# A change to a kernel

A Trainium2 kernel in raw Bass. Each change is traced through the code before it is run; then its result is given, and at the end why.

## The inputs

From the reference program:

~~~python
kernel_name = 'mk_adaln_d4_jaxref_r8_268b33'
~~~

The reference program's inputs, by name, type and shape:

~~~text
L0_attn_x: float32 [4, 1024, 128]
L0_attn_in_proj_w: float32 [128, 512]
L0_attn_conv_w: float32 [256, 4]
L0_attn_conv_b: float32 [256]
L0_attn_x_proj_w: float32 [256, 40]
L0_attn_dt_proj_w: float32 [8, 256]
L0_attn_dt_proj_b: float32 [256]
L0_attn_A_log: float32 [256, 16]
L0_attn_D_param: float32 [256]
L0_attn_out_proj_w: float32 [256, 128]
L0_ffn_controller: float32 [128, 16, 4]
L0_ffn_f1: float32 [128, 16, 4, 64]
L0_ffn_f2: float32 [16, 4, 64, 128]
L0_ffn_bias: float32 [16, 4, 64]
L0_c: float32 [4, 128]
L0_wmod: float32 [128, 768]
L1_attn_Wq: float32 [128, 128]
L1_attn_bq: float32 [128]
L1_attn_Wdown: float32 [128, 32]
L1_attn_bdown: float32 [32]
L1_attn_Wup: float32 [32, 256]
L1_attn_bup: float32 [256]
L1_attn_Wout: float32 [128, 128]
L1_attn_bout: float32 [128]
L1_ffn_Wg: float32 [16, 128]
L1_ffn_bg: float32 [16]
L1_ffn_Wgu: float32 [16, 128, 256]
L1_ffn_bgu: float32 [16, 256]
L1_ffn_Wd: float32 [16, 128, 128]
L1_ffn_bd: float32 [16, 128]
L1_c: float32 [4, 128]
L1_wmod: float32 [128, 768]
L2_attn_Wq: float32 [128, 128]
L2_attn_bq: float32 [128]
L2_attn_Wk: float32 [128, 128]
L2_attn_bk: float32 [128]
L2_attn_Wv: float32 [128, 128]
L2_attn_bv: float32 [128]
L2_attn_Wu: float32 [128, 128]
L2_attn_bu: float32 [128]
L2_attn_Wo: float32 [128, 128]
L2_attn_bo: float32 [128]
L2_attn_scale: float32 [128]
L2_ffn_gate_w: float32 [128, 8]
L2_ffn_w1: float32 [8, 128, 512]
L2_ffn_w2: float32 [8, 512, 128]
L2_c: float32 [4, 128]
L2_wmod: float32 [128, 768]
L3_attn_Wq: float32 [128, 128]
L3_attn_bq: float32 [128]
L3_attn_Wk: float32 [128, 128]
L3_attn_bk: float32 [128]
L3_attn_Wv: float32 [128, 128]
L3_attn_bv: float32 [128]
L3_attn_Wo: float32 [128, 128]
L3_attn_bo: float32 [128]
L3_ffn_ln_g: float32 [128]
L3_ffn_ln_b: float32 [128]
L3_ffn_Wr: float32 [128, 7]
L3_ffn_W1: float32 [7, 128, 512]
L3_ffn_W3: float32 [7, 128, 512]
L3_ffn_W2: float32 [7, 512, 128]
L3_ffn_W1s: float32 [128, 512]
L3_ffn_W3s: float32 [128, 512]
L3_ffn_W2s: float32 [512, 128]
L3_c: float32 [4, 128]
L3_wmod: float32 [128, 768]
~~~

## The kernel

This version passes the check below. Parts that the changes do not touch are left out, as marked.

~~~python
from contextlib import ExitStack
import concourse.bass as bass
from concourse import mybir
from concourse.alu_op_type import AluOpType as ALU
import numpy as np
F32 = mybir.dt.float32
BF16 = mybir.dt.bfloat16
U32 = mybir.dt.uint32
I32 = mybir.dt.int32
ACT = mybir.ActivationFunctionType
AX = mybir.AxisListType
P = 128
BATCH = 4
SEQ = 1024
TOK = BATCH * SEQ
TILE = 512
NT = TOK // TILE
TPB = SEQ // TILE
# ... lines 19 to 22 left out
SA, CA, GA, SB, CB, GB = range(6)
VECS = ([f"bg{e}" for e in range(16)] + [f"bu{e}" for e in range(16)]
# ... lines 25 to 31 left out
    def __init__(self, eng, sem, per_turn=0, turn=0):
        self.eng, self.sem, self.base, self.n = eng, sem, turn * per_turn, 0
# ... lines 34 to 44 left out
        self.nc, self.ins = nc, ins
        self.ctx = ctx
        self.ln_calls = 0
        def sb(name, shape, dt=F32):
            return ctx.enter_context(nc.sbuf_tensor(name, shape, dt))
        self.x_t = sb("x_t", [P, TOK])
        self.h_t = sb("h_t", [P, TOK])
        self.mod = sb("mod", [P, LAYERS, 6, NT])
# ... lines 53 to 56 left out
        self.upper, self.ones = sb("upper", [P, P], BF16), sb("ones", [P, P], BF16)
        self.slot_numbers, self.numbers = sb("slot_numbers", [P, 2, P]), sb("numbers", [P, 3, P])
        self.router_w = {"r1": sb("router_w1", [P, 16]), "r2": sb("router_w2", [P, 8])}
# ... lines 60 to 71 left out
def vec(c, name):
    k = VECS.index(name)
    return c.vecs[:, k:k + 1]
def stage_setup(c):
    nc, ins = c.nc, c.ins
    with ExitStack() as s:
# ... lines 78 to 87 left out
        loaded = s.enter_context(nc.semaphore("setup_loaded"))
# ... lines 89 to 92 left out
        with nc.Block() as block:
            @block.sync
            def _(sp):
# ... lines 96 to 102 left out
                sp.dma_start(c.ones[:, :], ins["ones_bf"]).then_inc(kept, 16)
# ... lines 104 to 135 left out
            def _(dve):
# ... lines 137 to 157 left out
                for l in range(LAYERS):
                    nc.vector.tensor_copy(
# ... lines 160 to 166 stand in the diff
    with ExitStack() as s:
        sq = s.enter_context(nc.sbuf_tensor(f"ln_sq{call}", [P, 2, TILE], F32))
# ... lines 169 to 172 left out
        var_ps = s.enter_context(nc.psum_tensor(f"ln_var_ps{call}", [P, 4, TILE], F32))
        eps_set = s.enter_context(nc.semaphore(f"ln_eps_set{call}"))
# ... lines 175 to 180 stand in the diff
                    if t >= 4:
                        pe.wait_ge(ln["xn"], base + t - 3)
                    nc.tensor.matmul(xc_ps[:, t % 4, :], c.center[:, :], src[:, tile(t)], start=True,
# ... lines 184 to 195 left out
            def _(act):
# ... lines 197 to 203 left out
                for t in range(NT):
# ... lines 205 to 210 left out
                    nc.scalar.activation(lv[:, t % 4, :], lv[:, t % 4, :], ACT.Exp, scale=-0.5).then_inc(ln["rstd"], 1)
            @block.vector
            def _(dve):
                nc.vector.memset(eps[:, :], LN_EPS).then_inc(eps_set, 1)
                for t in range(NT):
# ... lines 216 to 219 left out
                                            ALU.mult).then_inc(ln["xn"], 1)
                    dve.wait_ge(ln["xn"], base + t + 1)
# ... lines 222 to 231 stand in the diff
    with nc.Block() as block:
        @block.gpsimd
        def _(pool):
            first = 0
            for k in range(1, len(given_back) + 1):
                if k == len(given_back) or given_back[k] != given_back[k - 1] + 1:
                    pool.sem_clear(range(given_back[first], given_back[k - 1] + 1))
                    first = k
# ... lines 240 to 249 left out
LIMIT, ALPHA = 7.0, 1.702
def stage_dispatch(c, tag, experts, index, gates, token, prefetch, of_block=None, logits_bias=False, capacity=None,
                   per=None):
    nc, ins = c.nc, c.ins
    E = experts
    NB = token.shape[1]
    PAIRS = 2 * KT
# ... lines 257 to 262 left out
    with ExitStack() as s:
        def sb(name, shape, dt=F32):
            return s.enter_context(nc.sbuf_tensor(f"{tag}_{name}", shape, dt))
        def psum(name, shape):
            return s.enter_context(nc.psum_tensor(f"{tag}_{name}", shape, F32))
        def sem(name):
            return s.enter_context(nc.semaphore(f"{tag}_{name}"))
        wr, number, slot = c.router_w[tag], c.numbers[:, 0, :], c.slot_numbers
        rank = c.numbers[:, 2, P - E:P].unsqueeze(1).to_broadcast(full)
        upper, ones = c.upper, c.ones
# ... lines 273 to 277 left out
        dest, low, high = sb("dest", [P, PAIRS]), sb("low", [P, PAIRS]), sb("high", [P, PAIRS])
# ... lines 279 to 281 left out
        rows = sb("rows", [P, KT, P])
        lg_ps, token_ps = psum("lg_ps", full), psum("token_ps", [P, TILE])
        pre_ps, tot_ps, tr_ps = psum("pre_ps", [P, 2, TILE]), psum("tot_ps", [P, 2, TILE]), psum("tr_ps", [P, 2, TILE])
        (logits, turned, rows_ready, rows_out, step, ex_ready, ex_done, hots_done, counted, dest_ready, low_done,
         high_pool, high_dve, high_act, away, token_done) = (sem(n) for n in (
# ... lines 287 to 294 left out
        with nc.Block() as block:
# ... lines 296 to 338 left out
            def _(act):
# ... lines 340 to 347 left out
                for k, ch in enumerate(BY_ACT):
                    for g in range(ch * CH, (ch + 1) * CH):
                        last = nc.scalar.activation(hot_high[:, g, :], slot[:, 1, 0:NB], ACT.Abs,
# ... lines 351 to 353 left out
                    for g in range(ch * CH, (ch + 1) * CH):
                        last = nc.scalar.activation(hot_high[:, g, :], hot_high[:, g, :], ACT.Relu,
# ... lines 356 to 358 left out
            def _(pool):
                pool.wait_ge(dest_ready, 1)
                for ch in BY_POOL:
                    for g in range(ch * CH, (ch + 1) * CH):
                        last = nc.gpsimd.tensor_scalar(hot_high[:, g, :], slot[:, 1, 0:NB], high[:, g:g + 1],
# ... lines 364 to 366 left out
            def _(dve):
# ... lines 368 to 426 left out
                for n_, ch in enumerate(ORDER):
# ... lines 428 to 432 left out
                    if ch in BY_DVE:
                        for k in range(ch * CH, (ch + 1) * CH):
                            last = ts(hot_high[:, k, :], slot[:, 1, 0:NB], high[:, k:k + 1], number[:, k:k + 1],
# ... lines 436 to 450 left out
def stage_router(c, tag, experts, index, gates, logits_bias=False, capacity=None, per=None, of_block=None):
    nc, ins = c.nc, c.ins
# ... lines 453 to 455 left out
    with ExitStack() as s:
        def sb(name, shape, dt=F32):
            return s.enter_context(nc.sbuf_tensor(f"{tag}_{name}", shape, dt))
        def sem(name):
            return s.enter_context(nc.semaphore(f"{tag}_{name}"))
# ... lines 461 to 473 left out
        loaded, logits, step, ex_ready, ex_done, hots_done, counted = (
            sem(n) for n in ("loaded", "logits", "step", "ex_ready", "ex_done", "hots_done", "counted"))
        hots = sb("hots", [P, 2, KT, E], BF16)
        upper = sb("upper", [P, P], BF16)
        ones = sb("ones", [P, P], BF16)
# ... lines 479 to 485 left out
        if not capacity:
            NB = 2 * KT + E
# ... lines 488 to 595 left out
        first = s.enter_context(nc.sbuf_tensor(f"{tag}_first", [P, 4, P], F32))
# ... lines 597 to 599 left out
        before = 16 * 8 * c.mixtures
# ... lines 601 to 643 left out
def stage_experts(c, tag, E, F, index, of_block, back, clamped):
    nc, ins = c.nc, c.ins
    NB = 2 * KT + E
# ... lines 647 to 649 left out
    with ExitStack() as s:
        def sb(name, shape, dt=F32):
            return s.enter_context(nc.sbuf_tensor(f"{tag}_{name}", shape, dt))
        def sem(name):
            return s.enter_context(nc.semaphore(f"{tag}_{name}"))
# ... lines 655 to 660 left out
        if clamped:
            BIAS = E * (WIDE + P)
# ... lines 663 to 873 left out
def stage_moe2(c):
    tag, E, F, U = "m2", 8, 4, 4
    nc, ins = c.nc, c.ins
    NB = 2 * KT + E
    TURNS = NB // U
    with ExitStack() as s:
        def sb(name, shape, dt=F32):
            return s.enter_context(nc.sbuf_tensor(f"{tag}_{name}", shape, dt))
        def sem(name):
            return s.enter_context(nc.semaphore(f"{tag}_{name}"))
# ... lines 884 to 886 left out
        loaded = sem("loaded")
# ... lines 888 to 965 left out
                def weights(n):
                    e = act.value_load(of_block[0:1, n:n + 1], min_val=0, max_val=E - 1)
                    if n >= 3:
                        act.wait_ge(o_mm, n - 2)
                    nc.scalar.copy(w2s[:, n % 3, :], w2[:, bass.ds(e * (F * P), F * P)]).then_inc(w2_ready, 1)
# ... lines 971 to 982 left out
                def weights(n):
                    e = dve.value_load(of_block[0:1, n:n + 1], min_val=0, max_val=E - 1)
                    if n >= 3:
                        dve.wait_ge(h_mm, n - 2)
                    nc.vector.tensor_copy(w1s[:, n % 3, :], w1[:, bass.ds(e * (F * P), F * P)]).then_inc(w1_ready, 1)
# ... lines 988 to 1019 left out
def stage_moe1(c):
    tag, E, U = "m1", 16, 4
    nc, ins = c.nc, c.ins
    NB = 2 * KT + E
    TURNS = NB // U
    with ExitStack() as s:
        def sb(name, shape, dt=F32):
            return s.enter_context(nc.sbuf_tensor(f"{tag}_{name}", shape, dt))
        def sem(name):
            return s.enter_context(nc.semaphore(f"{tag}_{name}"))
# ... lines 1030 to 1032 left out
        BIAS = E * 3 * P
        bias, part, rest = sb("bias", [P, BIAS // P]), sb("part", [P, 3, BIAS // P], BF16), sb("rest", [P, 2, BIAS // P])
        bias3, ones3 = sb("bias3", [3, BIAS], BF16), sb("ones3", [3, P], BF16)
        parts = nc.dram_tensor(f"{tag}_bias_parts", (3, BIAS), BF16, kind="Internal").ap()
        (loaded, bias_in, bias_step, parts_ready, parts_out, bias3_in) = (sem(n) for n in (
            "loaded", "bias_in", "bias_step", "parts_ready", "parts_out", "bias3_in"))
# ... lines 1039 to 1218 left out
    nc, ins, E, F = c.nc, c.ins, 7, 4
# ... lines 1220 to 1225 left out
        def sb(name, shape, dt=F32):
            return s.enter_context(nc.sbuf_tensor(f"m3_{name}", shape, dt))
        def sem(name):
            return s.enter_context(nc.semaphore(f"m3_{name}"))
# ... lines 1230 to 1436 left out
HEADS, HD = 16, 8
SOFTMAX_SCALE = HD ** -0.5
def stage_head_attention(c):
    nc, ins = c.nc, c.ins
# ... lines 1441 to 1443 left out
        def sb(name, shape, dt=F32):
            return s.enter_context(nc.sbuf_tensor(f"h1_{name}", shape, dt))
        def psum(name, shape):
            return s.enter_context(nc.psum_tensor(f"h1_{name}", shape, F32))
        def sem(name):
            return s.enter_context(nc.semaphore(f"h1_{name}"))
# ... lines 1450 to 1491 left out
                def project(n):
                    u, j = divmod(n, NQ)
                    if j == 0:
                        pe.wait_ge(lat_ready, u + 1)
                    if n >= 2:
                        pe.wait_ge(share2, n - 1)
                    ps, here = qkv_ps[:, n % 2, :, :], lat[:, u % 2, j * P:(j + 1) * P]
                    nc.tensor.matmul(ps[:, 0, :], c.h_t[:, n * P:(n + 1) * P], wq[:, :], start=True, stop=False,
                                     skip_group_check=True)
                    nc.tensor.matmul(ps[:, 0, :], one[:, 0:P], bq[:, :], start=False, stop=True, skip_group_check=True)
                    nc.tensor.matmul(ps[:, 1:3, :], here, wkv[:, :, :], start=False, stop=True,
                                     skip_group_check=True).then_inc(qkv_mm, 1)
# ... lines 1504 to 1537 left out
                def copy(n):
                    act.wait_ge(qkv_mm, n + 1)
                    if n >= 3:
                        act.wait_ge(pool2, n - 2)
                        act.wait_ge(share1, n - 2)
                    nc.scalar.copy(qk[:, n % 3, :, :], qkv_ps[:, n % 2, 0:2, :])
                    nc.scalar.copy(vd[:, n % 3, :, :],
                                   qkv_ps[:, n % 2, 2, :].rearrange("p (g d) -> p d g", d=HD)).then_inc(qkv_ready, 1)
# ... lines 1546 to 1661 left out
def stage_linear_attention(c):
    nc, ins = c.nc, c.ins
    H = 8
    D = P // H
    CH = SEQ // P
    with ExitStack() as s:
        def sb(name, shape, dt=F32):
            return s.enter_context(nc.sbuf_tensor(f"a2_{name}", shape, dt))
        def psum(name, shape):
            return s.enter_context(nc.psum_tensor(f"a2_{name}", shape, F32))
        def sem(name):
            return s.enter_context(nc.semaphore(f"a2_{name}"))
# ... lines 1674 to 1696 left out
        with nc.Block() as block:
# ... lines 1698 to 1705 left out
            def _(pe):
                pe.wait_ge(S["loaded"], 16 * 5)
                with pe.Fori(0, BATCH) as b:
# ... lines 1709 to 1741 left out
                    def output(n):
# ... lines 1743 to 1749 left out
                        for h in range(H):
                            mm = nc.tensor.matmul(out_ps[:, h * D:(h + 1) * D], en[:, n % 2, h, :],
                                                  vn[:, n, h * D:(h + 1) * D], start=(n == 0 and h == 0), stop=(h == H - 1),
                                                  skip_group_check=True)
# ... lines 1754 to 1760 left out
                    def project(u):
                        pe.wait_ge(S["y_ready"], b * 2 + (u + 1))
                        if u:
                            pe.wait_ge(S["z_ready"], b * 2 + u)
                        nc.tensor.matmul(oo_ps[:, :], wo[:, :], y[:, u, :], start=True, stop=True).then_inc(S["o_mm"], 1)
# ... lines 1766 to 1817 left out
            def _(dve):
# ... lines 1819 to 1821 left out
                with dve.Fori(0, BATCH) as b:
                    def tokens(i):
                        dve.wait_ge(S["turned"], b * 4 + (i + 1))
                        dst = (vn, kn)[i // 2][:, (i % 2) * 4:(i % 2) * 4 + 4, :]
                        nc.vector.tensor_copy(dst, tr_ps[:, :].rearrange("p (j t) -> p j t", j=4)).then_inc(S["tok_ready"], 1)
                    for i in range(4):
# ... lines 1828 to 1832 left out
                        dve.wait_ge(S["exp_done"], b * 4 + (i + 1))
# ... lines 1834 to 1846 left out
                    for n in range(CH):
# ... lines 1848 to 1854 left out
                        if n == 0:
                            last = nc.vector.tensor_copy(kvs[:, 0, :], kvm[:, :])
                        else:
                            last = tt(kvs[:, n % 2, :], kvs[:, (n - 1) % 2, :], kvm[:, :], ALU.add)
                        last.then_inc(S["kvs_ready"], 1)
# ... lines 1860 to 1866 left out
                    for u in range(2):
                        t = b * 2 + u
                        dve.wait_ge(S["back"], b * 2 + (u + 1))
                        nc.vector.scalar_tensor_tensor(y[:, u, :], tr_ps[:, :], vec(c, "L2_scale"),
                                                       ut[:, u * TILE:(u + 1) * TILE], ALU.mult,
                                                       ALU.mult).then_inc(S["y_ready"], 1)
                        dve.wait_ge(S["o_mm"], b * 2 + (u + 1))
                        ts(z[:, u, :], oo_ps[:, :], vec(c, "L2_bo"), c.mod[:, 2, GA, bass.ds(t, 1)], ALU.add,
                           ALU.mult).then_inc(S["z_ready"], 1)
                        dve.wait_ge(S["z_ready"], b * 2 + (u + 1))
                        tt(c.x_t[:, bass.ts(t, TILE)], c.x_t[:, bass.ts(t, TILE)], z[:, u, :],
                           ALU.add).then_inc(S["x_ready"], 1)
                    dve.wait_ge(S["x_ready"], b * 2 + 2)
def layout_linear_attention(a, d, bf):
    d["a2_w"] = np.stack([a[f"L2_attn_W{n}"].T for n in "vuqk"], 1)
    d["a2_wo"] = a["L2_attn_Wo"].T
    d["a2_tri"] = np.triu(np.ones((P, P), np.float32))
# ... lines 1884 to 1886 left out
HG = 4
GROUPS = BATCH * HEADS // HG
# ... lines 1889 to 1903 stand in the diff
    nc, ins = c.nc, c.ins
    W = 64
    QT = SEQ // P
    STEPS = GROUPS * QT
    UNITS = GROUPS * 2
    AHEAD = 12
    BUFS_QK = 4
    with ExitStack() as s:
        def sb(name, shape, dt=F32):
            return s.enter_context(nc.sbuf_tensor(f"L3a_{name}", shape, dt))
        def psum(name, shape):
# ... lines 1915 to 1929 stand in the diff
        o_sb = sb("o_sb", [P, 2, TILE])
        od, y, z = sb("od", [P, 2, 2, TILE]), sb("y", [P, TILE]), sb("z", [P, TILE])
# ... lines 1932 to 1948 stand in the diff
        rec_at = {32 * (n // 2 + 1) + 20 + 4 * (n % 2): n for n in range(2 * BATCH - 2)}
# ... lines 1950 to 1976 stand in the diff
                                 o_sb[:, j % 2, :]).then_inc(stored[j % 2], 16)
                def load_weighed(n):
                    b, u = n // 2, n % 2
                    sp.wait_ge(stored[u], 16 * HG * (b + 1))
                    if b:
                        sp.wait_ge(y_ready, n - 1)
                    rows = weighed[b * HG * P:(b + 1) * HG * P, u * TILE:(u + 1) * TILE].rearrange(
                        "(h r) t -> h r t", r=32)
                    for k in range(2):
# ... lines 1986 to 2027 stand in the diff
                    if n:
                        pool.wait_ge(o_mm, n)
                    nc.gpsimd.tensor_tensor(y[:, :], od[:, n % 2, 0, :], od[:, n % 2, 1, :], ALU.mult).then_inc(y_ready, 1)
                def added(n):
                    at = slice(n * TILE, (n + 1) * TILE)
                    pool.wait_ge(z_ready, n + 1)
                    nc.gpsimd.tensor_tensor(c.x_t[:, at], c.x_t[:, at], z[:, :], ALU.add).then_inc(x_ready, 1)
                rest(0)
                for i in range(8):
                    if i + 1 < 8:
                        rest(i + 1)
                    rest_of_rest(i)
                for k in range(STEPS):
                    if k - 1 in qk_at:
                        rest(qk_at[k - 1])
                    if k - 2 in qk_at:
                        rest_of_rest(qk_at[k - 2])
# ... lines 2045 to 2054 left out
            def _(pe):
                issued = {"qk": 0, "v": 0, "o": 0}
                def pj_free(kind):
                    for reader, before in ((f_ready, "qk"), (va_ready, "v"), (z_ready, "o")):
                        if issued[before]:
                            pe.wait_ge(reader, issued[before])
                    issued[kind] += 1
                def project(i):
                    b, u, x = i // 4, i // 2 % 2, i % 2
                    at = (b * TPB + u) * TILE
                    pj_free("qk")
                    nc.tensor.matmul(pj[:, :], w[:, x, :], c.h_t[:, at:at + TILE], start=True, stop=True).then_inc(qk_mm, 1)
                def values(n):
                    b, shift, u = n // 4, n // 2 % 2 == 0, n % 2
                    pj_free("v")
                    for j in range(4):
# ... lines 2071 to 2073 left out
                        mm = nc.tensor.matmul(pj[cut:, j * P:(j + 1) * P], c.h_t[:, start:start + P - cut], w[:, 2, :],
                                              start=True, stop=True)
                    mm.then_inc(v_mm, 1)
                def out(n):
                    pj_free("o")
                    pe.wait_ge(y_ready, n + 1)
                    nc.tensor.matmul(pj[:, :], w[:, 3, :], y[:, :], start=True, stop=True).then_inc(o_mm, 1)
                def keys(m, blk):
                    first = m * P + blk * W - W
                    return slice(max(first, 0), first + P)
                def maximum(k):
                    g, m = divmod(k, QT)
                    u = g % BUFS_QK
                    if m == 0:
                        pe.wait_ge(loaded[u], LOADS * (g // BUFS_QK + 1))
                    if k >= 2:
                        pe.wait_ge(mx_done, k - 1)
                    nc.tensor.matmul(mx_ps[:, k % 2, :], c.ident_bf[:, :], masks[:, 0 if m else 1, :], start=True,
                                     stop=False, skip_group_check=True)
# ... lines 2093 to 2101 stand in the diff
                    pe.wait_ge(mx_done, 4 * j + 4)
                    if j:
                        pe.wait_ge(neg_parts, j)
                    nc.tensor.transpose(tr_ps[0:16, :], neg[:, j % 2, :, :].rearrange("p h q -> p (h q)"),
                                        c.ident[:, :]).then_inc(neg_turned, 1)
                def score(k):
                    g, m = divmod(k, QT)
                    u = g % BUFS_QK
# ... lines 2110 to 2125 stand in the diff
                    b, hg = divmod(g, HG)
                    j = k // 4
                    pe.wait_ge(exp_done, k + 1)
                    if k % 32 == 0:
                        pe.wait_ge(va_ready, 4 * (b + 1))
                    if k % 4 == 0 and j >= 2:
                        pe.wait_ge(acc_out, j - 1)
                    for blk in range(2):
                        for h in range(HG):
                            col, at = (blk * HG + h) * W, k % 4 * P + blk * W
                            mm = nc.tensor.matmul(acc[32 * h:32 * h + 2 * HD, j % 2, at:at + W],
# ... lines 2137 to 2149 stand in the diff
                for k in range(AHEAD):
                    maximum(k)
                    if k % 4 == 2 and k > 4:
                        turn(k // 4 - 1)
                for k in range(WARM):
# ... lines 2155 to 2165 stand in the diff
                        project(qk_at[k])
                    if k in v_at:
                        values(v_at[k])
# ... lines 2169 to 2171 left out
                out(2 * BATCH - 2)
                out(2 * BATCH - 1)
            @block.scalar
# ... lines 2175 to 2194 stand in the diff
                    src = pj[:, :].rearrange("p (j h d) -> p j h d", j=4, h=HEADS)
                    if shift and u == 0:
                        nc.scalar.copy(dst[W:, 0, :, :], src[W:, 0, :, :])
                        nc.scalar.copy(dst[:, 1:, :, :], src[:, 1:, :, :]).then_inc(va_ready, 1)
                    else:
                        nc.scalar.copy(dst, src).then_inc(va_ready, 1)
                def reciprocal(n):
                    act.wait_ge(od_in[n % 2], 32 * (n // 2 + 1))
                    den = od[:, n % 2, 1, :]
                    nc.scalar.activation(den, den, ACT.Ln).then_inc(rec_chain, 1)
                    act.wait_ge(rec_chain, n + 1)
                    nc.scalar.activation(den, den, ACT.Exp, scale=-1.0).then_inc(rec_ready, 1)
                nc.scalar.preload_act_table_set(LN_EXP_SET)
                high(0)
                high(1)
                middle(0)
                for i in range(8):
                    if i + 1 < 8:
                        middle(i + 1)
# ... lines 2214 to 2221 stand in the diff
                        act.wait_ge(pv_done, k - 1)
                    nc.scalar.activation(p[:, k % 2, :], st_ps[:, k % 2, :], ACT.Exp, scale=SOFTMAX_SCALE).then_inc(exp_done, 1)
                    if k - 1 in qk_at:
                        high(qk_at[k - 1])
                    if k - 2 in qk_at:
                        middle(qk_at[k - 2])
                    if k - 3 in qk_at:
                        low(qk_at[k - 3])
                    if k - 1 in v_at:
                        take_values(v_at[k - 1])
# ... lines 2232 to 2234 left out
                    reciprocal(n)
            @block.vector
# ... lines 2237 to 2245 stand in the diff
                    nc.vector.tensor_reduce(neg[:, k // 4 % 2, :, k % 4:k % 4 + 1],
                                            mx_ps[:, k % 2, :].rearrange("p (h t) -> p h t", h=HG), AX.X, ALU.max,
                                            negate=True).then_inc(mx_done, 1)
# ... lines 2249 to 2255 stand in the diff
                        if r == 2:
                            nc.vector.tensor_copy(out, src).then_inc(neg_parts, 1)
                            break
                        nc.vector.tensor_copy(out, src).then_inc(neg_chain, 1)
                        dve.wait_ge(neg_chain, n + 2 * r + 1)
                        nc.vector.tensor_tensor(nr[:, j % 2, r, :], src, out, ALU.subtract).then_inc(neg_chain, 1)
                        dve.wait_ge(neg_chain, n + 2 * r + 2)
                        src = nr[:, j % 2, r, :]
                def evacuate(j):
                    dve.wait_ge(pv_done, 4 * j + 4)
                    if j >= 2:
                        dve.wait_ge(stored[j % 2], 16 * (j // 2))
                    nc.vector.tensor_copy(o_sb[:, j % 2, :], acc[:, j % 2, :]).then_inc(acc_out, 1)
                def gated(n):
                    dve.wait_ge(o_mm, n + 1)
                    if n:
# ... lines 2272 to 2287 stand in the diff
                        split(k // 4 - 1)
                for k in range(STEPS):
                    if k + AHEAD < STEPS:
                        maximum(k + AHEAD)
                    if k % 4 == 0 and k // 4 + 2 < UNITS:
# ... lines 2293 to 2299 left out
                evacuate(UNITS - 1)
                for n in range(2 * BATCH - 2, 2 * BATCH):
                    gated(n)
def layout_window_attention(a, d, bf):
    order = np.arange(P).reshape(4, HG, HD).transpose(0, 2, 1).reshape(P)
    d["L3_w"] = np.stack([a["L3_attn_Wq"].T[:, order], a["L3_attn_Wk"].T[:, order], a["L3_attn_Wv"].T,
                          a["L3_attn_Wo"].T], 1)
    W, never = 64, -1e9
# ... lines 2308 to 2310 left out
    first = np.where(t < W, never, seen)
# ... lines 2312 to 2314 left out
def stage_mamba(c):
    nc, ins = c.nc, c.ins
    NS, TAPS = 16, 4
    RANK = P // 16
    ROWS = 3 * 2 * NS
    STEPS = 2 * NS
    with ExitStack() as s:
        def sb(name, shape, dt=F32):
            return s.enter_context(nc.sbuf_tensor(f"ma_{name}", shape, dt))
        def psum(name, shape):
            return s.enter_context(nc.psum_tensor(f"ma_{name}", shape, F32))
        def sem(name):
            return s.enter_context(nc.semaphore(f"ma_{name}"))
# ... lines 2328 to 2339 left out
        bc, rest = sb("bc", [ROWS + RANK, SEQ]), sb("rest", [ROWS, SEQ])
# ... lines 2341 to 2346 left out
        b_in = [sem(f"b_in{k}") for k in range(4)]
# ... lines 2348 to 2374 left out
        with nc.Block() as block:
# ... lines 2376 to 2399 left out
            def _(pe):
# ... lines 2401 to 2405 left out
                def conv_taps(b, i, ps, ks):
                    t, h = divmod(i, 2)
                    pe.wait_ge(S["h_ready"], b * 2 + t + 1)
                    for k in ks:
# ... lines 2410 to 2412 left out
                        mm = nc.tensor.matmul(ps[:, cut:], w_conv[:, k, h * P:(h + 1) * P],
                                              c.h_t[:, at:at + TILE - cut], start=(k == TAPS - 1), stop=(k == 0),
                                              skip_group_check=True)
# ... lines 2416 to 2799 left out
    rows = np.arange(96)
# ... lines 2801 to 2803 left out
def stage_slots(c):
    nc, ins = c.nc, c.ins
    G = 16
    SLOTS = P // 2
    GROUPS = TOK // G
    GPT = P // G
    PAIRS = SLOTS // 2
    F = P // 2
    with ExitStack() as s:
        def sb(name, shape, dt=F32):
            return s.enter_context(nc.sbuf_tensor(f"f0_{name}", shape, dt))
        def sem(name):
            return s.enter_context(nc.semaphore(f"f0_{name}"))
# ... lines 2817 to 2821 left out
        loaded, weights = sem("loaded"), sem("weights")
# ... lines 2823 to 2954 left out
        with ExitStack() as s4, nc.Block() as block:
            tr_ps, o_ps = (s4.enter_context(nc.psum_tensor(f"f0_{n}", [P, 2, TILE], F32)) for n in ("tr_ps", "o_ps"))
            out_rows = s4.enter_context(nc.sbuf_tensor("f0_out_rows", [P, 2, TILE], F32))
            parts = P // 32
# ... lines 2959 to 2966 left out
            def _(pe):
# ... lines 2968 to 2976 left out
                for k in range(KT):
# ... lines 2978 to 2988 left out
                    mm.then_inc(S["o_mm"], 1)
# ... lines 2990 to 2994 left out
            def _(dve):
                for k in range(1, KT, 2):
                    take_rows(dve, nc.vector.tensor_copy, k)
                    t = k * P // TILE
                    if (k + 1) * P % TILE == 0:
                        dve.wait_ge(S["o_mm"], k + 1)
# ... lines 3001 to 3003 left out
def layout_slots(a, d, bf):
# ... lines 3005 to 3007 left out
    rows = np.arange(P)
    d["f0_parity"] = (rows[:, None] // 64 == np.arange(2)[None]).astype(np.float32)
    d["f0_quarter"] = (rows[:, None] // 32 == np.arange(4)[None]).astype(np.float32)
# ... lines 3011 to 3013 left out
def build(nc, ins, out):
    with ExitStack() as ctx:
# ... lines 3016 to 3018 left out
        adaln(c, 0, SB, CB)
        stage_slots(c)
        adaln(c, 1, SA, CA)
        stage_head_attention(c)
        adaln(c, 1, SB, CB)
        stage_moe1(c)
        recycle_semaphores(c)
        adaln(c, 2, SA, CA)
        stage_linear_attention(c)
# ... lines 3028 to 3034 stand in the diff
        stage_store(c, out)
def rope_swap(v):
    return v.reshape(v.shape[:-1] + (P // 8, 2, 4))[..., ::-1, :].reshape(v.shape)
def vectors(a):
# ... lines 3039 to 3042 left out
    for h in range(2):
        half = slice(h * P, (h + 1) * P)
# ... lines 3045 to 3097 left out
    ins = {k[3:]: nc.dram_tensor(k, v.shape, mybir.dt.from_np(v.dtype), kind="ExternalInput").ap()
           for k, v in arrays.items()}
# ... lines 3100 to 3103 left out
~~~

## The check

Each version is built for the chip and then run in the instruction-level simulator with its race detector on. The run must end, and the outputs must be finite and agree with the reference within bounds. A version can fail by a data race, a semaphore race, a deadlock, NaN or inf, wrong values, a read of memory that it has not written, or a refusal by the build. The simulator fills memory that was never written with NaN and refuses most reads of bytes that still belong to an earlier tile.

## Change 1, to the kernel above

~~~diff
--- before.py
+++ after.py
@@ -160,7 +160,7 @@
                         c.mod[:, l, :, :].rearrange("p k (b u) -> p k b u", u=TPB),
                         raw[:, l, :, :].unsqueeze(3).to_broadcast([P, 6, BATCH, TPB])).then_inc(step, 1)
                 dve.wait_ge(step, 11 + LAYERS)
-def stage_norm(c, src, dst, scale, shift):
+def stage_norm(c, src, dst, scale, shift, sync=None, pool_=None):
     nc, base, call = c.nc, c.ln_calls * NT, c.ln_calls
     c.ln_calls += 1
     ln = c.ln
@@ -175,6 +175,10 @@
         def tile(t):
             return slice(t * TILE, (t + 1) * TILE)
         with nc.Block() as block:
+            if sync:
+                block.sync(sync)
+            if pool_:
+                block.gpsimd(pool_)
             @block.tensor
             def _(pe):
                 def center(t):
@@ -222,10 +226,10 @@
                     nc.vector.tensor_scalar(dst[:, tile(t)], xn[:, t % 2, :], scale(t), shift(t), ALU.mult,
                                             ALU.add).then_inc(ln["h"], 1)
                 dve.wait_ge(ln["h"], base + NT)
-def adaln(c, layer, k_shift, k_scale):
+def adaln(c, layer, k_shift, k_scale, sync=None, pool_=None):
     stage_norm(c, c.x_t, c.h_t,
                lambda t: c.mod[:, layer, k_scale, bass.ds(t, 1)],
-               lambda t: c.mod[:, layer, k_shift, bass.ds(t, 1)])
+               lambda t: c.mod[:, layer, k_shift, bass.ds(t, 1)], sync, pool_)
 def recycle_semaphores(c):
     nc = c.nc
     given_back = sorted(nc.released_uncleared_semaphores)
@@ -1889,15 +1893,17 @@
 GCH = HG * HD
 KP = 9 * HD
 SOFTMAX_SCALE = HD ** -0.5
-def load_group(sp, parts, g, q9, k9, done):
+def load_piece(sp, q_parts, k_parts, g, n, q9, k9, done):
     rows = slice(g * HD, (g + 1) * HD)
-    keys = parts[1, rows, :, :, :].rearrange("d r h t -> (d r) (h t)")
-    for a in range(3):
-        at = slice(a * 3 * HD, (a + 1) * 3 * HD)
-        q = parts[0, rows, a, :, :].rearrange("d h t -> d (h t)")
-        sp.dma_start(q9[at, :, :].rearrange("p h t -> p (h t)"),
+    a = n // 2
+    at = slice(a * 3 * HD, (a + 1) * 3 * HD)
+    if n % 2 == 0:
+        q = q_parts[rows, a, :, :, :].rearrange("d u h t -> d (u h t)")
+        sp.dma_start(q9[at, :, :, :].rearrange("p u h t -> p (u h t)"),
                      q.unsqueeze(1).to_broadcast([HD, 3, HG * SEQ])).then_inc(done, 16)
-        sp.dma_start(k9[at, :, :].rearrange("p h t -> p (h t)"), keys).then_inc(done, 16)
+    else:
+        sp.dma_start(k9[at, :, :].rearrange("p h t -> p (h t)"),
+                     k_parts[rows, :, :, :].rearrange("d r h t -> (d r) (h t)")).then_inc(done, 16)
 LOADS = 6 * 16
 WARM = 5
 def stage_window_attention(c):
@@ -1915,15 +1921,30 @@
             return s.enter_context(nc.psum_tensor(f"L3a_{name}", shape, F32))
         def sem(name):
             return s.enter_context(nc.semaphore(f"L3a_{name}"))
-        parts = nc.dram_tensor("L3_parts", (2, GROUPS * HD, 3, HG, SEQ), BF16, kind="Internal").ap()
-        neg_rows = nc.dram_tensor("L3_neg", (UNITS * 3, HG * SEQ // 2), BF16, kind="Internal").ap()
+        q_parts = nc.dram_tensor("L3_q_parts", (GROUPS * HD, 3, TPB, HG, TILE), BF16, kind="Internal").ap()
+        k_parts = nc.dram_tensor("L3_k_parts", (GROUPS * HD, 3, HG, SEQ), BF16, kind="Internal").ap()
         weighed = nc.dram_tensor("L3_out", (GROUPS * P, SEQ), F32, kind="Internal").ap()
         w = sb("w", [P, 4, P])
         masks = sb("masks", [P, 4, TILE], BF16)
-        q9 = [sb(f"q9_{i}", [KP + 3, HG, SEQ], BF16) for i in range(BUFS_QK)]
         k9 = [sb(f"k9_{i}", [KP + 3, HG, SEQ], BF16) for i in range(BUFS_QK)]
         va = [sb(f"va_{i}", [P, 2, QT, HEADS, 2 * HD]) for i in range(2)]
-        f, r1, pt = sb("f", [P, 2, TILE]), sb("r1", [P, 2, TILE]), sb("pt", [P, 2, 3, TILE], BF16)
+        in_w, ones_k, ones_v = sem("in_w"), sem("ones_k"), sem("ones_v")
+        def weights(sp):
+            sp.dma_start(w[:, :, :], ins["L3_w"]).then_inc(in_w, 16)
+            sp.dma_start(masks[:, :, :], ins["L3_masks"]).then_inc(in_w, 16)
+            sp.wait_ge(in_w, 32)
+        def ones(pool):
+            for i in range(2):
+                nc.gpsimd.memset(va[i][0:W, 0, 0, :, 0:HD], 0.0).then_inc(ones_v, 1)
+                pool.wait_ge(ones_v, 2 * i + 1)
+                nc.gpsimd.memset(va[i][:, :, :, :, HD:].rearrange("p s m h d -> p (s m h) d"), 1.0).then_inc(ones_v, 1)
+                pool.wait_ge(ones_v, 2 * i + 2)
+            for i in range(BUFS_QK):
+                nc.gpsimd.memset(k9[i][64:, :, :], 1.0).then_inc(ones_k, 1)
+            pool.wait_ge(ones_k, BUFS_QK)
+        adaln(c, 3, SA, CA, weights, ones)
+        q9 = [sb(f"q9_{i}", [KP + 3, TPB, HG, TILE], BF16) for i in range(BUFS_QK)]
+        f, r1, pt = sb("f", [P, 4, TILE]), sb("r1", [P, 2, TILE]), sb("pt", [P, 4, 3, TILE], BF16)
         neg = sb("neg", [P, 2, HG, 4])
         np_, nr = sb("neg_parts", [16, 2, 3, P], BF16), sb("neg_rest", [16, 2, 2, P])
         p = sb("p", [P, 2, TILE])
@@ -1932,17 +1953,17 @@
         c0 = sb("c0", [P, 1])
         mx_ps, st_ps, acc = (psum(n, [P, 2, TILE]) for n in ("mx_ps", "st_ps", "acc"))
         pj, tr_ps = psum("pj", [P, TILE]), psum("tr_ps", [P, P])
-        (in_w, in_masks, ones_k, ones_v, acc_set, c0_mm, c0_set, qk_mm, f_ready, hi, r1_ready, mid, r2_ready, lo, v_mm,
-         va_ready, mx_mm, mx_done, neg_turned, neg_chain, neg_parts, neg_out, st_ready, exp_done, pv_done, acc_out,
+        (acc_set, c0_mm, c0_set, qk_mm, f_ready, hi, r1_ready, mid, r2_ready, lo, v_mm,
+         va_ready, mx_mm, mx_done, neg_turned, neg_chain, neg_parts, st_ready, exp_done, pv_done, acc_out,
          rec_chain, rec_ready, y_ready, o_mm, z_ready, x_ready) = (sem(n) for n in (
-             "in_w", "in_masks", "ones_k", "ones_v", "acc_set", "c0_mm", "c0_set", "qk_mm", "f_ready", "hi", "r1_ready",
+             "acc_set", "c0_mm", "c0_set", "qk_mm", "f_ready", "hi", "r1_ready",
              "mid", "r2_ready", "lo", "v_mm", "va_ready", "mx_mm", "mx_done", "neg_turned", "neg_chain", "neg_parts",
-             "neg_out", "st_ready", "exp_done", "pv_done", "acc_out", "rec_chain", "rec_ready", "y_ready", "o_mm",
+             "st_ready", "exp_done", "pv_done", "acc_out", "rec_chain", "rec_ready", "y_ready", "o_mm",
              "z_ready", "x_ready"))
         loaded = [sem(f"loaded{i}") for i in range(BUFS_QK)]
         neg_in = [sem(f"neg_in{i}") for i in range(4)]
         stored = [sem(f"stored{i}") for i in range(2)]
-        pt_out = [sem(f"pt_out{i}") for i in range(2)]
+        pt_out = [sem(f"pt_out{i}") for i in range(4)]
         od_in = [sem(f"od_in{i}") for i in range(2)]
         qk_at = {32 * (i // 4 - 2) + 17 + 4 * (i % 4): i for i in range(8, 4 * BATCH)}
         v_at = {32 * (n // 4 - 1) + 9 + 2 * (n % 4): n for n in range(4, 4 * BATCH)}
@@ -1950,27 +1971,27 @@
         with nc.Block() as block:
             @block.sync
             def _(sp):
-                sp.dma_start(w[:, :, :], ins["L3_w"]).then_inc(in_w, 16)
-                sp.dma_start(masks[:, :, :], ins["L3_masks"]).then_inc(in_masks, 16)
                 def store_parts(i):
                     b, u, x = i // 4, i // 2 % 2, i % 2
                     sp.wait_ge(lo, i + 1)
+                    rows = slice(b * HG * HD, (b + 1) * HG * HD)
                     for r in range(3):
-                        sp.dma_start(parts[x, b * HG * HD:(b + 1) * HG * HD, r, :, u * TILE:(u + 1) * TILE],
-                                     pt[:, i % 2, r, :]).then_inc(pt_out[i % 2], 16)
-                def load(g):
-                    k = 4 * (g // HG + 1)
-                    for x in range(2):
-                        sp.wait_ge(pt_out[x], 48 * (k // 2))
-                    sp.wait_ge(ones_k, g % BUFS_QK + 1)
-                    load_group(sp, parts, g, q9[g % BUFS_QK], k9[g % BUFS_QK], loaded[g % BUFS_QK])
+                        to = k_parts[rows, r, :, u * TILE:(u + 1) * TILE] if x else q_parts[rows, r, u, :, :]
+                        sp.dma_start(to, pt[:, i % 4, r, :]).then_inc(pt_out[i % 4], 16)
+                def load(g, first, last):
+                    if first == 0:
+                        for x in range(4):
+                            sp.wait_ge(pt_out[x], 48 * (g // HG + 1))
+                        if g >= BUFS_QK:
+                            sp.wait_ge(st_ready, QT * (g - BUFS_QK + 1))
+                    for n in range(first, last):
+                        load_piece(sp, q_parts, k_parts, g, n, q9[g % BUFS_QK], k9[g % BUFS_QK], loaded[g % BUFS_QK])
                 def maxima(j):
-                    rows = neg_rows[3 * j:3 * j + 3, :]
+                    to = q9[j // 2 % BUFS_QK]
                     sp.wait_ge(neg_parts, j + 1)
-                    sp.dma_start(rows.rearrange("r (q t) -> q r t", t=P), np_[:, j % 2, :, :]).then_inc(neg_out, 16)
-                    sp.wait_ge(neg_out, 16 * (j + 1))
-                    sp.dma_start(q9[j // 2 % BUFS_QK][KP:KP + 3, :, j % 2 * TILE:(j % 2 + 1) * TILE],
-                                 rows.rearrange("r (h t) -> r h t", h=HG)).then_inc(neg_in[j % 4], 16)
+                    for r in range(3):
+                        sp.dma_start(to[KP + r:KP + r + 1, j % 2, :, :].rearrange("r h t -> r (h t)"),
+                                     np_[:, j % 2, r, :]).then_inc(neg_in[j % 4], 16)
                 def store(j):
                     sp.wait_ge(acc_out, j + 1)
                     sp.dma_start(weighed[j // 2 * P:(j // 2 + 1) * P, j % 2 * TILE:(j % 2 + 1) * TILE],
@@ -1986,42 +2007,38 @@
                         sp.dma_start(od[:, u, k, :], rows[:, k * HD:(k + 1) * HD, :]).then_inc(od_in[u], 16)
                 for i in range(4):
                     store_parts(i)
-                for g in range(BUFS_QK):
-                    load(g)
+                load(0, 0, 6)
+                load(1, 0, 6)
                 for i in range(4, 8):
                     store_parts(i)
+                load(2, 0, 6)
                 for j in range(2):
                     maxima(j)
                 for h in range(UNITS):
-                    if h % 2 == 0 and h and h // 2 + 3 < GROUPS:
-                        sp.wait_ge(st_ready, 4 * h)
-                        load(h // 2 + 3)
                     if h:
                         store(h - 1)
                     if h + 2 < UNITS:
                         maxima(h + 2)
+                    if h // 2 + 3 < GROUPS:
+                        load(h // 2 + 3, 3 * (h % 2), 3 * (h % 2) + 3)
                     for at, i in qk_at.items():
                         if (at + 3) // 4 == h:
                             store_parts(i)
                     for at, n in rec_at.items():
                         if at // 4 - 1 == h:
                             load_weighed(n)
+                load_weighed(2 * BATCH - 2)
                 store(UNITS - 1)
-                for n in range(2 * BATCH - 2, 2 * BATCH):
-                    load_weighed(n)
+                load_weighed(2 * BATCH - 1)
             @block.gpsimd
             def _(pool):
-                nc.gpsimd.memset(va[0][0:W, 0, 0, :, 0:HD], 0.0)
-                nc.gpsimd.memset(va[1][0:W, 0, 0, :, 0:HD], 0.0)
-                nc.gpsimd.memset(va[0][:, :, :, :, HD:].rearrange("p s m h d -> p (s m h) d"), 1.0).then_inc(ones_v, 1)
-                nc.gpsimd.memset(va[1][:, :, :, :, HD:].rearrange("p s m h d -> p (s m h) d"), 1.0).then_inc(ones_v, 1)
                 def rest(i):
                     pool.wait_ge(hi, i + 1)
-                    nc.gpsimd.tensor_tensor(r1[:, i % 2, :], f[:, i % 2, :], pt[:, i % 2, 0, :],
+                    nc.gpsimd.tensor_tensor(r1[:, i % 2, :], f[:, i % 4, :], pt[:, i % 4, 0, :],
                                             ALU.subtract).then_inc(r1_ready, 1)
                 def rest_of_rest(i):
                     pool.wait_ge(mid, i + 1)
-                    nc.gpsimd.tensor_tensor(f[:, i % 2, :], r1[:, i % 2, :], pt[:, i % 2, 1, :],
+                    nc.gpsimd.tensor_tensor(f[:, i % 4, :], r1[:, i % 2, :], pt[:, i % 4, 1, :],
                                             ALU.subtract).then_inc(r2_ready, 1)
                 def divided(n):
                     pool.wait_ge(rec_ready, n + 1)
@@ -2093,9 +2110,9 @@
                     for h in range(HG):
                         for blk in range(2):
                             cut = W if m + blk == 0 else 0
-                            at = m * P + blk * W
+                            at = m % 4 * P + blk * W
                             mm = nc.tensor.matmul(mx_ps[blk * W:(blk + 1) * W, k % 2, h * P + cut:(h + 1) * P],
-                                                  q9[u][0:KP, h, at:at + W], k9[u][0:KP, h, keys(m, blk)], start=False,
+                                                  q9[u][0:KP, m // 4, h, at:at + W], k9[u][0:KP, h, keys(m, blk)], start=False,
                                                   stop=True, skip_group_check=True)
                     mm.then_inc(mx_mm, 1)
                 def turn(j):
@@ -2110,16 +2127,16 @@
                     if k >= 2:
                         pe.wait_ge(exp_done, k - 1)
                     if k % 4 == 0:
-                        pe.wait_ge(neg_in[k // 4 % 4], 16 * (k // 16 + 1))
+                        pe.wait_ge(neg_in[k // 4 % 4], 48 * (k // 16 + 1))
                     nc.tensor.matmul(st_ps[:, k % 2, :], c.ident_bf[:, :], masks[:, 2 if m else 3, :], start=True,
                                      stop=False, skip_group_check=True)
                     for blk in range(2):
                         cut = W if m + blk == 0 else 0
-                        at = m * P + blk * W
+                        at = m % 4 * P + blk * W
                         for h in range(HG):
                             col = (blk * HG + h) * W
                             mm = nc.tensor.matmul(st_ps[cut:, k % 2, col:col + W], k9[u][:, h, keys(m, blk)],
-                                                  q9[u][:, h, at:at + W], start=False, stop=True, skip_group_check=True)
+                                                  q9[u][:, m // 4, h, at:at + W], start=False, stop=True, skip_group_check=True)
                     mm.then_inc(st_ready, 1)
                 def weigh(k):
                     g, m = divmod(k, QT)
@@ -2137,13 +2154,13 @@
                                                   va[b % 2][:, blk, m, HG * hg + h, :], p[:, k % 2, col:col + W],
                                                   start=True, stop=True, skip_group_check=True)
                     mm.then_inc(pv_done, 1)
-                pe.wait_ge(in_w, 16)
                 nc.tensor.matmul(tr_ps[:, 0:1], w[:, 3, :], vec(c, "L3_bv"), start=True, stop=True).then_inc(c0_mm, 1)
-                for i in range(8):
+                for i in range(4):
                     project(i)
                 for n in range(4):
                     values(n)
-                pe.wait_ge(in_masks, 16)
+                for i in range(4, 8):
+                    project(i)
                 pe.wait_ge(c0_set, 1)
                 for k in range(WARM):
                     nc.tensor.matmul(st_ps[:, k % 2, :], c.mean_w[:, :], c.h_t[:, 0:TILE], start=True, stop=True)
@@ -2155,11 +2172,11 @@
                     nc.tensor.matmul(st_ps[:, k % 2, :], c.mean_w[:, :], c.h_t[:, 0:TILE], start=True, stop=True)
                 pe.wait_ge(acc_set, 1)
                 for k in range(STEPS):
+                    score(k)
                     if k + AHEAD < STEPS:
                         maximum(k + AHEAD)
                     if k % 4 == 0 and k // 4 + 2 < UNITS:
                         turn(k // 4 + 2)
-                    score(k)
                     if k:
                         weigh(k - 1)
                     if k in qk_at:
@@ -2175,20 +2192,18 @@
             def _(act):
                 def share(i, r, src, ready, done):
                     act.wait_ge(ready, i + 1)
-                    if r == 0 and i >= 2:
-                        act.wait_ge(pt_out[i % 2], 48 * (i // 2))
-                    nc.scalar.copy(pt[:, i % 2, r, :], src[:, i % 2, :]).then_inc(done, 1)
+                    if r == 0 and i >= 4:
+                        act.wait_ge(pt_out[i % 4], 48 * (i // 4))
+                    nc.scalar.copy(pt[:, i % 4, r, :], src).then_inc(done, 1)
                 def high(i):
-                    share(i, 0, f, f_ready, hi)
+                    share(i, 0, f[:, i % 4, :], f_ready, hi)
                 def middle(i):
-                    share(i, 1, r1, r1_ready, mid)
+                    share(i, 1, r1[:, i % 2, :], r1_ready, mid)
                 def low(i):
-                    share(i, 2, f, r2_ready, lo)
+                    share(i, 2, f[:, i % 4, :], r2_ready, lo)
                 def take_values(n):
                     b, shift, u = n // 4, n // 2 % 2 == 0, n % 2
                     act.wait_ge(v_mm, n + 1)
-                    if n < 2:
-                        act.wait_ge(ones_v, 2)
                     if b >= 2:
                         act.wait_ge(pv_done, 32 * (b - 1))
                     dst = va[b % 2][:, 0 if shift else 1, 4 * u:4 * u + 4, :, 0:HD]
@@ -2214,8 +2229,8 @@
                     low(i)
                     if i + 2 < 8:
                         high(i + 2)
-                for n in range(4):
-                    take_values(n)
+                    if 1 <= i < 5:
+                        take_values(i - 1)
                 for k in range(STEPS):
                     act.wait_ge(st_ready, k + 1)
                     if k >= 2:
@@ -2237,9 +2252,9 @@
             def _(dve):
                 def take(i):
                     dve.wait_ge(qk_mm, i + 1)
-                    if i >= 2:
-                        dve.wait_ge(lo, i - 1)
-                    nc.vector.tensor_scalar(f[:, i % 2, :], pj[:, :], vec(c, "L3_bk" if i % 2 else "L3_bq"), None,
+                    if i >= 4:
+                        dve.wait_ge(lo, i - 3)
+                    nc.vector.tensor_scalar(f[:, i % 4, :], pj[:, :], vec(c, "L3_bk" if i % 2 else "L3_bq"), None,
                                             ALU.add).then_inc(f_ready, 1)
                 def maximum(k):
                     dve.wait_ge(mx_mm, k + 1)
@@ -2249,7 +2264,7 @@
                 def split(j):
                     dve.wait_ge(neg_turned, j + 1)
                     if j >= 2:
-                        dve.wait_ge(neg_out, 16 * (j - 1))
+                        dve.wait_ge(neg_in[j % 4 - 2], 48 * ((j - 2) // 4 + 1))
                     src, n = tr_ps[0:16, :], 4 * j
                     for r in range(3):
                         out = np_[:, j % 2, r, :]
@@ -2272,16 +2287,13 @@
                         dve.wait_ge(x_ready, n)
                     nc.vector.tensor_scalar(z[:, :], pj[:, :], c0[:, :], c.mod[:, 3, GA, n:n + 1], ALU.add,
                                             ALU.mult).then_inc(z_ready, 1)
-                nc.vector.memset(k9[0][64:, :, :], 1.0).then_inc(ones_k, 1)
+                nc.vector.memset(acc[:, :, :], 0.0).then_inc(acc_set, 1)
                 dve.wait_ge(c0_mm, 1)
                 nc.vector.tensor_tensor(c0[:, :], tr_ps[:, 0:1], vec(c, "L3_bo"), ALU.add).then_inc(c0_set, 1)
                 for i in range(4):
                     take(i)
-                for u in range(1, BUFS_QK):
-                    nc.vector.memset(k9[u][64:, :, :], 1.0).then_inc(ones_k, 1)
                 for i in range(4, 8):
                     take(i)
-                nc.vector.memset(acc[:, :, :], 0.0).then_inc(acc_set, 1)
                 for k in range(AHEAD):
                     maximum(k)
                     if k % 4 == 2 and k > 4:
@@ -3028,7 +3040,6 @@
         adaln(c, 2, SB, CB)
         stage_moe2(c)
         recycle_semaphores(c)
-        adaln(c, 3, SA, CA)
         stage_window_attention(c)
         adaln(c, 3, SB, CB)
         stage_moe3(c)
~~~

### Trace

**Step 1. The hunks in order.**
- `stage_norm` and `adaln` take `sync` and `pool_`, registered on the norm Block.
- `load_group` becomes `load_piece`: six pieces, q from `q_parts`, k from `k_parts`, q9 shaped `[75, 2, 4, 512]`.
- `stage_window_attention` allocates w, masks, k9, va, `in_w`, `ones_k` and `ones_v`, calls `adaln(c, 3, SA, CA, weights, ones)`, and then allocates q9, f (4 slots), pt (4 slots) and the PSUM tensors.
- Semaphores: `in_masks` and `neg_out` go, `pt_out` becomes 4.
- SP: `store_parts`, `load`, `maxima` (three direct SBUF DMAs) and the loop order change.
- Pool: the memsets go, slots become `i % 4`.
- PE: q9 indices, the `neg_in` count of 48, projections split around `values`, and `score(k)` moved first.
- ACT: slots and sources in `share`, no `ones_v` wait, `take_values(i - 1)` moved inside the prologue loop.
- DVE: `take`, `split`, the memset order. `build` loses its own adaln call.

**Step 2. Space.** Does the early adaln overfill PSUM? Its `var_ps` is `[P, 4, TILE]`, 4 banks, and `xc_ps` is indexed `t % 4`, another 4. The window's PSUM tensors (2+2+2+1+1 = 8 banks) are created after adaln returns, and the norm tensors live in its own `with ExitStack()`. They do not overlap.
In SBUF, f grows by 4096 bytes and pt by 6144. The printed large tensors are x_t and h_t 32768, w and masks 6144, q9+k9+va 98304, f+r1+pt 24576, neg and its parts about 3.7 KB, and p, o_sb, od, y, z 20480. That is about 186,000 bytes of about 212,800. The other persistent tensors are partly left out, so the total cannot be formed; the large tensors listed leave about 27 KB.

**Step 3. Initialisation.** Who writes w, masks, the ones and the zeros before the first read? `weights` waits for `in_w` 32, the sum of both DMAs. `ones` waits after each va memset (values 1, 2, 3, 4) and for `ones_k` 4. Both finish inside the norm Block, before the attention Block. The k9 memset starts at partition 64 and covers 11 rows; rows 64 to 71 are later overwritten by loads. The memory is SBUF, which GpSimd can write.

**Step 4. Layout.** For q, `q_parts[rows, r, u, :, :]` is `[32, 4, 512]`, matching 128 partitions by 512. Reading `(u h t)` gives 4096 elements per row into q9's `(u h t)`. PE reads `[m // 4, h, m % 4 * P + blk * W]`: m = 5, blk = 1 gives half 1, column 192, which is token 704. That agrees with the old index 5·128+64. Pieces n = 0..5 give a = 0,0,1,1,2,2 and 96 increments, equal to `LOADS`.

**Step 5. The maxima path.** `np_[:, j % 2, r, :]` is 16 partitions by 128, ordered h·4+q, and it fills one row of 2048. Three DMAs give 48. `split(2)` waits for `neg_in[0]` at 48; `split(4)` indexes -2, which is `neg_in[2]`, at 48; `split(5)` takes `neg_in[3]`. `turn(j + 4)` is issued at k = 4(j+2), after `score(4j)` has waited, so increments of j and j+4 do not mix.

**Step 6. Steady-state SP.** At h = 2, `load(4, 0, 3)` waits for `st_ready` 8, the end of group 0's scores, before overwriting buffer 0. `maximum(32)` needs it at k = 20. At h = 3, `store(2)` needs `weigh(11)`, issued at k = 12, and the second half follows. `load(8)` wants `pt_out` 144; stores 8 to 11 are issued at h = 5, 6, 7, 8, before h = 10. Moving `score(k)` ahead also holds: `score(8)` needs `turn(2)`, issued at k = 0.

**Step 7. The f and pt slots.** `take(4)` waits `lo` 1, releasing slot 0. `high(4)` waits `pt_out[0]` at 48. r1 keeps two slots: `rest(2)` waits `hi` 3, and `high(2)` comes after `middle(0)` on ACT. These reuse rules are consistent. The remaining resource in this prologue is the single `pj` bank.

**Step 8. PE prologue.** PE now issues projections 0..3, values 0..3, projections 4..7. `pj_free` waits for every kind issued so far:
`if issued[before]: pe.wait_ge(reader, issued[before])`.
- `project(0)` to `project(3)`: waits up to `f_ready` 3.
- `values(0)`: `f_ready` 4.
- `values(1)`: `f_ready` 4, `va_ready` 1.
- `values(2)`: `va_ready` 2.
- `values(3)`: `va_ready` 3.
- `project(4)`: `f_ready` 4, `va_ready` 4.

DVE supplies `f_ready` 1..4, since `take(0)` to `take(3)` have no `lo` wait. Its `take(4)` begins with `dve.wait_ge(qk_mm, i + 1)`, value 5, which only `project(4)` can supply.

**Step 9. ACT prologue.** Does ACT deliver `va_ready` 4 without needing `f_ready` 5? By hand:
- Before the loop: `high(0)`, `high(1)`, `middle(0)`.
- i = 0: `middle(1)`, `low(0)`, `high(2)` (`f_ready` 3).
- i = 1: `middle(2)`, `low(1)`, `high(3)` (`f_ready` 4), `take_values(0)`. The last waits `v_mm` 1, which `values(0)` gives, so `va_ready` becomes 1.
- i = 2: `middle(3)` needs `r1_ready` 4 and `low(2)` needs `r2_ready` 3. Pool gives both: `rest(3)` needs only `hi` 4, and `rest_of_rest(2)` needs `mid` 3. Then `high(4)` runs `share(4, 0, f[:, 0, :], f_ready, hi)`, whose first line is `act.wait_ge(ready, i + 1)`, `f_ready` 5.

`take_values(1)` stands after that `high(4)` in the same trip.

**Step 10. Closing the chain.** ACT waits for `f_ready` 5. Its only source is `take(4)`, which waits for `qk_mm` 5 from `project(4)`. PE is at `values(2)`, waiting for `va_ready` 2, with `project(4)` behind it. `va_ready` 2 comes from `take_values(1)`, behind ACT's own wait. The Trainium skill states that the ScalarE queue is strict FIFO and that MATMULs stay in program order, and a wait on a sequencer holds what follows.

Could anything else raise these counts? `f_ready` is incremented only in `take`, and `va_ready` only in `take_values`. The removed code issued all eight projections first and took values after the loop, so it never formed this cycle. No timing avoids it.

**Step 11. Weighing.** Layout, `neg_in` counts, slot reuse, initialisation and PSUM lifetime hold on the printed lines. The space total is only partly visible, a small risk of an earlier refusal. The cycle of Steps 8 to 10 is certain on every schedule and lies in the attention prologue, before any output is written. The forecast is a hang: ACT at `f_ready` 5, DVE at `qk_mm` 5, PE at `va_ready` 2.

Verdict before the run: it deadlocks (chance of passing: 3 in 100).

### Result

The version deadlocked.

~~~text
DeadlockException: Deadlock detected!
simulate(): machine quiescent with 33 timeline(s) still parked — deadlock:
  core 0 I-17956: parked on SemWait { wait: SyncWait { sync_type: semaphore, id: 202, ant_name: Some("L3a_lo"), wait_mode: sem_ge_imm, wait_value: Some(4), wait_reg: None }, receive_overhead_ns: 0 }
  core 0 I-18418: parked on SemWait { wait: SyncWait { sync_type: semaphore, id: 161, ant_name: Some("L3a_hi"), wait_mode: sem_ge_imm, wait_value: Some(5), wait_reg: None }, receive_overhead_ns: 35 }
  core 0 I-18530: parked on SemWait { wait: SyncWait { sync_type: semaphore, id: 200, ant_name: Some("L3a_va_ready"), wait_mode: sem_ge_imm, wait_value: Some(2), wait_reg: None }, receive_overhead_ns: 29 }
[cut]
~~~

## Trying a fix

Steps 8 to 10 found it. In the cut message, `L3a_va_ready` 2 is `values(2)` on PE, `L3a_hi` 5 is Pool's `rest(4)`, and `L3a_lo` 4 is SP's `store_parts(3)`. All four `take_values` must precede `high(4)`; moving them on ACT keeps the new PE order.

~~~diff
--- before.py
+++ after.py
@@ -2230,6 +2230,7 @@
                     if i + 2 < 8:
                         high(i + 2)
-                    if 1 <= i < 5:
-                        take_values(i - 1)
+                    if i == 1:
+                        for n in range(4):
+                            take_values(n)
                 for k in range(STEPS):
                     act.wait_ge(st_ready, k + 1)
~~~

After `high(3)`, ACT needs only `v_mm` 1 to 4, so `va_ready` reaches 4 and `project(4)` can supply `take(4)` and `high(4)`. `low(0)` and `low(1)` already release `take(4)` and `take(5)`; `low(2)` and `low(3)` need nothing later than `high(4)`. No count or allocation changes. The remaining risk is a fault in the SP order, the `neg_in` counts or the left-out lines that the early hang hid; the printed counts agree, so a pass is likely. Chance of passing: 86 in 100.

The patched version passed the check.

The run confirms that collecting the four value tiles before `high(4)` opens the cycle, with Pool, PE and DVE unchanged; it was not run on a chip. The patch cures the fault. It gives up the spread of `take_values` over trips 1 to 4, and orders a little more than needed: `middle(3)` and `low(2)` could run before some of these calls. No other printed place needs the same mend.

## Why change 1 failed

The deciding rule comes from the code's waits plus in-order issue on each engine, as the Trainium skill states for the ScalarE queue and for MATMULs. Before the change, PE issued all eight projections ahead of `values(0)`, and ACT took values only after its share loop, so no projection of the prologue stood behind a value copy. A chip would hang as well (not run).

The trace in hindsight. Steps 8 to 10 decided it. Step 2 leans on left-out lines for the size of `xc_ps` and for the SBUF total; the large tensors it lists recount to 185,984 bytes. The failing run settles that the build accepts the space. The pass of the patched version supports Steps 4 to 6 on layout, `neg_in` counts and steady-state order. Step 9 followed Pool only to `rest_of_rest(2)`. The next call, `rest(4)`, waits for `hi` 5 and holds back `rest_of_rest(3)`, so `low(3)` has to stay behind `high(4)` unless Pool's order changes too. The patch leaves it there.

To carry over. When producers that share a buffer, here the one `pj` bank, are reordered on an engine, replay each consumer engine's calls in program order against the new sequence, and check that no look-ahead call such as `high(i + 2)` waits for a producer standing behind a result that engine has yet to take. Check helper engines' look-ahead, such as `rest(i + 1)`, at the same boundary.
